# Deeper matmul run-ahead into the first expert, with the hand-over from the combine weights to the experts reordered

A Trainium2 kernel in raw Bass, reviewed for correctness before it was run.

## The reference

~~~python
import numpy as np
import jax
import jax.numpy as jnp
def _softmax(x, axis=-1):
    return jax.nn.softmax(x, axis=axis)
def _gelu(x):
    return jax.nn.gelu(x, approximate=True)
def _silu(x):
    return jax.nn.silu(x)
def _sigmoid(x):
    return jax.nn.sigmoid(x)
def _layernorm(x, axis=-1, eps=1e-05):
    m = jnp.mean(x, axis=axis, keepdims=True)
    v = jnp.var(x, axis=axis, keepdims=True)
    return (x - m) / jnp.sqrt(v + eps)
def _scatter_add(tgt, idx, src, axis=0):
    return tgt.at[idx].add(src)
def _segment_sum(src, seg, n):
    return jax.ops.segment_sum(src, seg, n)
kernel_name = 'mk_sandwich_d1_jaxref_r4_ac2704'
def setup_inputs(seed: int=0):
    np.random.seed(seed)
    _w = jnp.asarray
    def _L0_attn_setup():
        import jax, jax.numpy as jnp
        import numpy as np
        DIM = 256
        HEADS = 16
        EPS = 1e-12
        key = jax.random.key(seed)
        ks = jax.random.split(key, 6)
        b, n, dim, h = (2, 512, DIM, HEADS)
        x = jax.random.normal(ks[0], (b, n, dim), dtype=jnp.float32)
        w_qkv = jax.random.normal(ks[1], (3 * dim, dim), dtype=jnp.float32) / np.sqrt(dim)
        w_out = jax.random.normal(ks[2], (dim, dim), dtype=jnp.float32) / np.sqrt(dim)
        b_out = jax.random.normal(ks[3], (dim,), dtype=jnp.float32) * 0.02
        norm_g = jnp.ones((1, h, 1, 1), dtype=jnp.float32)
        norm_b = jnp.zeros((1, h, 1, 1), dtype=jnp.float32)
        return {'x': x, 'w_qkv': w_qkv, 'w_out': w_out, 'b_out': b_out, 'norm_g': norm_g, 'norm_b': norm_b}
    _L0_attn_in = _L0_attn_setup()
    def _L0_ffn_setup():
        import jax, jax.numpy as jnp
        import numpy as np
        B, SEQ, DIM = (2, 1024, 256)
        E, S = (8, 128)
        HID = 4 * DIM
        SCALE = DIM ** 0.5
        def rmsnorm(x, gamma):
            n = jnp.linalg.norm(x, axis=-1, keepdims=True)
            return x / jnp.maximum(n, 1e-12) * SCALE * gamma
        key = jax.random.key(seed)
        ks = jax.random.split(key, 4)
        w_init = lambda k, shape: jax.random.normal(k, shape, dtype=jnp.float32) * 0.02
        return {'x': jax.random.normal(ks[0], (B, SEQ, DIM), dtype=jnp.float32), 'norm_gamma': jnp.ones((DIM,), jnp.float32), 'slot_norm_gamma': jnp.ones((DIM,), jnp.float32), 'slot_embeds': jax.random.normal(ks[1], (E, S, DIM), dtype=jnp.float32), 'w1': w_init(ks[2], (E, DIM, HID)), 'b1': jnp.zeros((E, HID), jnp.float32), 'w2': w_init(ks[3], (E, HID, DIM)), 'b2': jnp.zeros((E, DIM), jnp.float32)}
    _L0_ffn_in = _L0_ffn_setup()
    _d = {'L0_attn_x': _L0_attn_in['x'], 'L0_attn_w_qkv': _L0_attn_in['w_qkv'], 'L0_attn_w_out': _L0_attn_in['w_out'], 'L0_attn_b_out': _L0_attn_in['b_out'], 'L0_attn_norm_g': _L0_attn_in['norm_g'], 'L0_attn_norm_b': _L0_attn_in['norm_b'], 'L0_ffn_norm_gamma': _L0_ffn_in['norm_gamma'], 'L0_ffn_slot_norm_gamma': _L0_ffn_in['slot_norm_gamma'], 'L0_ffn_slot_embeds': _L0_ffn_in['slot_embeds'], 'L0_ffn_w1': _L0_ffn_in['w1'], 'L0_ffn_b1': _L0_ffn_in['b1'], 'L0_ffn_w2': _L0_ffn_in['w2'], 'L0_ffn_b2': _L0_ffn_in['b2']}
    _x0 = _d['L0_attn_x']
    _d['L0_attn_x'] = jax.random.normal(jax.random.fold_in(jax.random.key(seed), 1), (8, 512, 256), dtype=_x0.dtype)
    del _x0
    return _d
def reference(L0_attn_x, L0_attn_w_qkv, L0_attn_w_out, L0_attn_b_out, L0_attn_norm_g, L0_attn_norm_b, L0_ffn_norm_gamma, L0_ffn_slot_norm_gamma, L0_ffn_slot_embeds, L0_ffn_w1, L0_ffn_b1, L0_ffn_w2, L0_ffn_b2):
    def _L0_attn_ref(x, w_qkv, w_out, b_out, norm_g, norm_b):
        import jax, jax.numpy as jnp
        import numpy as np
        DIM = 256
        HEADS = 16
        EPS = 1e-12
        b, n, dim = x.shape
        h = HEADS
        d = dim // h
        qkv = jnp.einsum('bnm,om->bno', x, w_qkv)
        qkv = qkv.reshape(b, n, 3, h, d)
        q, k, v = [jnp.transpose(qkv[:, :, i], (0, 2, 1, 3)) for i in range(3)]
        dots = jnp.einsum('bhid,bhjd->bhij', q, k)
        norm = jnp.sqrt(jnp.sum(dots * dots, axis=-1, keepdims=True))
        attn = dots / jnp.maximum(norm, EPS) * norm_g + norm_b
        out = jnp.einsum('bhij,bhjd->bhid', attn, v)
        out = jnp.transpose(out, (0, 2, 1, 3)).reshape(b, n, dim)
        return jnp.einsum('bnm,om->bno', out, w_out) + b_out
    def _L0_ffn_ref(x, norm_gamma, slot_norm_gamma, slot_embeds, w1, b1, w2, b2):
        import jax, jax.numpy as jnp
        import numpy as np
        B, SEQ, DIM = (2, 1024, 256)
        E, S = (8, 128)
        HID = 4 * DIM
        SCALE = DIM ** 0.5
        def rmsnorm(x, gamma):
            n = jnp.linalg.norm(x, axis=-1, keepdims=True)
            return x / jnp.maximum(n, 1e-12) * SCALE * gamma
        xn = rmsnorm(x, norm_gamma)
        sn = rmsnorm(slot_embeds, slot_norm_gamma)
        logits = jnp.einsum('bnd,esd->bnes', xn, sn)
        dispatch = jax.nn.softmax(logits, axis=1)
        b, n, e, s = logits.shape
        combine = jax.nn.softmax(logits.reshape(b, n, e * s), axis=-1)
        slots = jnp.einsum('bnd,bnes->besd', xn, dispatch)
        h = jnp.einsum('besd,edh->besh', slots, w1) + b1[None, :, None, :]
        h = jax.nn.gelu(h, approximate=False)
        eo = jnp.einsum('besh,ehd->besd', h, w2) + b2[None, :, None, :]
        eo = eo.reshape(b, e * s, DIM)
        out = jnp.einsum('bmd,bnm->bnd', eo, combine)
        return out
    x = L0_attn_x
    x = x + _layernorm(_L0_attn_ref(_layernorm(x, axis=-1), L0_attn_w_qkv, L0_attn_w_out, L0_attn_b_out, L0_attn_norm_g, L0_attn_norm_b), axis=-1)
    x = x + _layernorm(_L0_ffn_ref(_layernorm(x, axis=-1), L0_ffn_norm_gamma, L0_ffn_slot_norm_gamma, L0_ffn_slot_embeds, L0_ffn_w1, L0_ffn_b1, L0_ffn_w2, L0_ffn_b2), axis=-1)
    return x
_drawn_inputs = setup_inputs
def setup_inputs(seed=0):
    import zlib
    import numpy as np
    out = dict(_drawn_inputs(seed))
    spreads = {'L0_attn_norm_g': (1.0, 0.2),
     'L0_attn_norm_b': (0.0, 0.1),
     'L0_ffn_norm_gamma': (1.0, 0.2),
     'L0_ffn_slot_norm_gamma': (1.0, 0.2),
     'L0_ffn_b1': (0.0, 0.1),
     'L0_ffn_b2': (0.0, 0.1)}
    factors = {'L0_attn_b_out': 4.533}
    for name, (base, spread) in spreads.items():
        noise = np.random.default_rng([zlib.crc32(name.encode()), seed]).standard_normal(out[name].shape)
        drawn = base * np.exp(spread * noise) if base else spread * noise
        out[name] = jnp.asarray(drawn.astype(out[name].dtype))
    for name, factor in factors.items():
        out[name] = (out[name] * factor).astype(out[name].dtype)
    return out
~~~

## The kernel before

This version passed the check below.

Parts that the change does not touch are left out, as marked.

~~~python
from contextlib import ExitStack
import concourse.bass as bass
from concourse import mybir
from concourse.bass import ds
F32 = mybir.dt.float32
F32R = mybir.dt.float32r
ALU = mybir.AluOpType
ACT = mybir.ActivationFunctionType
AX = mybir.AxisListType
def attention_then_soft_moe(nc, x, wqkv_t, wout_t, bout, norm_g, norm_b, gamma, slot_gamma,
                            slots_in, w1, b1, w2, b2, identity, head_mask, head_pick, out):
    P = 128
    B, N, D = x.shape
    E, _, HID = w1.shape
    S = slots_in.shape[1]
    NT = N // P
    KD = D // P
    KH = HID // P
    HALVES = 2
    EH = E // HALVES
    BH = B // HALVES
    HALF = BH * S
    DZ = D + 2
    HPT = head_pick.shape[1]
    RING = 4
    XRING = 4
    LN_EPS = 1e-5
    NORM_EPS = 1e-12
    ROOT_D = float(D) ** 0.5
    PASSES = [(0, 0), (0, 1), (1, 0)]
    assert S == P and N == 512 and D == 256 and B == 8 and E == 8 and HALF == 512
    x2_dram = nc.dram_tensor("x2_scratch", [B, N, D], F32, kind="Internal").ap()
    comb_dram = nc.dram_tensor("combine_scratch", [B, E, P, N], F32, kind="Internal").ap()
# ... lines 34 to 39 left out
    with ExitStack() as ctx:
        def sem(name):
            return ctx.enter_context(nc.semaphore(name))
        def sb_in(scope):
            return lambda name, shape, dt=F32: scope.enter_context(nc.sbuf_tensor(name, shape, dt))
# ... lines 45 to 166 left out
        bank = [ctx.enter_context(nc.psum_tensor(f"bank{i}", [P, 512], F32)) for i in range(8)]
# ... lines 168 to 262 left out
        slots_in_psum = sem("slots_in_psum")
        slots_ready = sem("slots_ready")
        run_min_step = sem("run_min_step")
        min_in_psum = sem("min_in_psum")
        tok_min_ready = sem("tok_min_ready")
        diag_ready = sem("diag_ready")
        shift_in_psum = sem("shift_in_psum")
# ... lines 270 to 275 left out
        h_in_psum = sem("h_in_psum")
        h_act = sem("h_act")
        h_hi = sem("h_hi")
        h_split = sem("h_split")
# ... lines 280 to 286 left out
        comb_used = sem("comb_used")
        pad_set = sem("pad_set")
        w2_summed = sem("w2_summed")
        w2_centred = sem("w2_centred")
        b2_summed = sem("b2_summed")
        b2_centred = sem("b2_centred")
        mix_squared = sem("mix_squared")
        mix_rooted = sem("mix_rooted")
        mix_inverted = sem("mix_inverted")
        out_ready = sem("out_ready")
        end_mixed = sem("end_mixed")
        end_squared = sem("end_squared")
        end_rooted = sem("end_rooted")
        end_inverted = sem("end_inverted")
        end_ready = sem("end_ready")
        end_stored = sem("end_stored")
        N_CONSTS = 7
        N_BIAS = 2
        N_WARM = 11
        PAIRS = B // 2
        ROUND_AT = [4, 6, 10, 12]
        REST_AT = [5, 7, 12, 14]
        SUM_AT, MEAN_AT, CENTRE_AT = (3, 4), 5, (6, 8)
        BEGUN = 3
        OUT_ROW_AT = [(B - 3, 3), (B - 3, 5), (B - 2, 1), (B - 2, 3), (B - 2, 5), (B - 1, 1), (B - 1, 3), (B - 1, 5)]
        def attention_finished(eng):
            eng.wait_ge(proj_ready, B)
            eng.wait_ge(snT_ready, KD * HALVES)
        def last_front_finished(eng):
            eng.wait_ge(heads_in_psum, B)
            eng.wait_ge(xn_split, B)
        def is_batch(b, n):
            return isinstance(b, int) and b == n
        def neg_logits(b, m):
            return neg_lt0[:, m // 2, m % 2, :] if is_batch(b, 0) else neg_lt[:, m, :]
        def dispatch(b, m):
            return disp0[:, m % RING // 2, m % 2, :] if is_batch(b, 0) else disp[:, m % RING, :]
        def dispatch_cols(b, m):
            return [(neg_max0 if is_batch(b, 0) else neg_max)[:, m:m + 1],
                    (z_disp0 if is_batch(b, 0) else z_disp)[:, m:m + 1],
                    (rz_disp0 if is_batch(b, 0) else rz_disp)[:, m:m + 1]]
        def weights_finished(eng):
            eng.wait_ge(slots_ready, B * HALVES * KD)
            eng.wait_ge(comb_exp, B * E)
            for r in range(RING):
                eng.wait_ge(comb_stored[r], 16 * B * E // RING)
        def experts_finished(eng):
            eng.wait_ge(eo_steps, E * HALVES * KH)
            eng.wait_ge(eo_ready, E * HALVES)
        def alone(eng):
            eng.nop(nofuse=True)
        def x_rows(b, t, n):
            return xin[:, ds((b % XRING) * NT + t, n), :]
        def weight_half(q, n, c):
            parts, raw = ((w1_r[q], w1_raw), (w2_r[q], w2_raw))[n]
            size = raw.shape[1] // 2
            rows = slice(c * size, (c + 1) * size)
            return raw[:, rows], parts[:, 0, rows], parts[:, 1, rows]
        def eo_rows(b):
            return slots_eo[:].rearrange("p (e f) n -> p e (f n)", f=HALVES)[:, :, ds(b * D, D)]
        def rest_of_eo(eng, b, u, h):
            eng.wait_ge(eor_hi, b * HALVES + h + 1)
            if not (isinstance(b, int) and b < 2):
                eng.wait_ge(comb_used, (b - 1) * E)
            alone(eng)
            es = slice(h * EH, (h + 1) * EH)
            eng.tensor_tensor(eo_r[u][:, 1, es, 0:D], eo_rows(b)[:, es], eo_r[u][:, 0, es, 0:D].bitcast(F32),
                              ALU.subtract).then_inc(eor_split[h], 1)
        def y_of(b):
            return y[:, ds(b % 2, 1)].rearrange("p a t d -> p (a t) d")
        block = ctx.enter_context(nc.Block())
        @block.sync
        def _(sp):
            def load_x(b):
                sp.dma_start(xin[:, ds((b % XRING) * NT, NT), :], x_v[:, ds(b * NT, NT), :]).then_inc(x_loaded, 16)
            for c in range(2):
                rows = slice(c * NT // 2, (c + 1) * NT // 2)
                sp.dma_start(xin[:, rows, :], x_v[:, rows, :]).then_inc(first_loaded[c], 16)
            sp.dma_start(ident[:], identity).then_inc(ident_loaded, 16)
            wqkv_v = wqkv_t.rearrange("(k p) o -> p k o", p=P)
            sp.dma_start(wqkvT[:, :, 0:D], wqkv_v[:, :, 0:D]).then_inc(wq_loaded, 16)
            sp.dma_start(wqkvT[:, :, D:3 * D], wqkv_v[:, :, D:3 * D]).then_inc(wkv_loaded, 16)
            for c in range(2):
# ... lines 370 to 380 left out
            def store_x2(b):
                sp.wait_ge(x2_ready, (b + 1) * NT)
                sp.dma_start(x2_v[:, ds(b * NT, NT), :], proj[:]).then_inc(x2_stored, 16)
            for b in (2, 3):
                sp.wait_ge(x_loaded, 16 * (b - 1))
                load_x(b)
            sp.dma_start(b1_sb[:], b1).then_inc(bias_loaded, 16)
            sp.dma_start(b2_bc[:], b2.to_broadcast([P, E, D])).then_inc(bias_loaded, 16)
            with sp.Fori(4, B) as b:
# ... lines 390 to 393 left out
            def load_x2(b):
                sp.dma_start(x2[:], x2_v[:, ds(b * NT, NT), :]).then_inc(x2_loaded, 16)
            sp.wait_ge(x2_stored, 16 * (B - 4))
            load_x2(0)
# ... lines 398 to 404 left out
            def load_weights(e):
                sp.dma_start(w1_raw, w1_v[:, ds(e * KD, KD), :]).then_inc(w_loaded, 16)
                sp.dma_start(w2_raw, w2_v[:, ds(e * KH, KH), :]).then_inc(w_loaded, 16)
            def store_combine(b, m):
                sp.wait_ge(comb_exp, b * E + m + 1)
                sp.dma_start(comb_v[:, ds(b * E + m, 1), :], comb[:, m % RING:m % RING + 1, :])\
                    .then_inc(comb_stored[m % RING], 16)
            def reload_and_store(b):
                sp.wait_ge(y_ready, b + 1)
                load_x2(b + 1)
                for m in range(E):
                    store_combine(b - 1, m)
            with sp.Fori(1, BH) as b:
                reload_and_store(b)
            store_x2(B - 1)
            reload_and_store(BH)
            sp.wait_ge(x2_squared, B * NT)
            sp.wait_ge(x2_stored, 16 * B)
            load_weights(0)
            with sp.Fori(BH + 1, B - 1) as b:
                reload_and_store(b)
            for b in (B - 2, B - 1):
# ... lines 427 to 435 left out
            def load_combine(b, u):
                sp.dma_start(comb_in[u], comb_v[:, ds(b * E, E), :]).then_inc(comb_loaded[u], 16)
            def load_residual(b, u):
                sp.dma_start(x2_d[:, u], x2_v[:, ds(b * NT, NT), :]).then_inc(x2d_loaded[u], 16)
            def store_out(b, u):
                sp.wait_ge(out_ready, b + 1)
                sp.dma_start(out_v[:, ds(b * NT, NT), :], mix[:, u]).then_inc(out_stored[u], 16)
            load_combine(0, 0)
            sp.wait_ge(h_in_psum, E * HALVES * KH)
# ... lines 445 to 515 left out
        def _(pe):
# ... lines 517 to 579 left out
            def gram_times_q(b, first, second):
                pe.wait_ge(heads_ready, b + 1)
                if not first:
                    pe.wait_ge(oT_split, b)
                    pe.wait_ge(snT_ready, KD if second else KD * HALVES)
                for h in range(KD):
                    last = pe.matmul(bank[4 + h][:, :], heads[:, h, 0, :], qT[:, h, :], start=True, stop=True)
# ... lines 587 to 661 left out
            def transpose_y(b, u, first=False, to=6):
# ... lines 663 to 667 left out
                for k in range(KD):
                    if not first and k == 0:
                        pe.wait_ge(tok_min_ready, b - 1)
                    if not first and k == 1:
                        pe.wait_ge(comb_shifted, (b - 1) * E)
# ... lines 673 to 694 left out
            def fill_slots(b, h, k, part, first=False):
                if part == 0:
                    pe.wait_ge(disp_split, b * E + (h + 1) * EH)
                    pe.wait_ge(y_split, b * KD + k + 1)
                    if h > 0 or not first:
                        pe.wait_ge(slots_ready, (b * HALVES + h - 1) * KD + k + 1)
                n_part = len(fill_steps) // 2
                for n in range(part * n_part, (part + 1) * n_part):
# ... lines 703 to 714 left out
            def spread_shift(b, last=False):
                pe.wait_ge(diag_ready, (b + 1) * NT)
                if last:
                    pe.wait_ge(comb_shifted, b * E)
                else:
                    pe.wait_ge(yT_ready, (b + 2) * KD)
                pe.matmul(bank[7][:, :], ones_r[:], diag[:].rearrange("p t n -> p (t n)"), start=True, stop=True)\
                    .then_inc(shift_in_psum, 1)
            def leftover(b, m, first=False, last=False):
                if m == 0:
                    transpose_min(b, last)
                if m == 0 or m == 1 and not last:
                    transpose_dispatch(b, E - 2 + m, first)
                if m < 6:
# ... lines 729 to 759 left out
                for m in range(E):
                    logits(b, m, False)
                    if m == E - 1 and not last:
                        transpose_y(b + 1, 1 - u)
                    if m >= 2:
                        transpose_dispatch(b, m - 2)
                    leftover(b - 1, m, second)
                    if m >= 6:
                        fill_slots(b, 0, 0, m - 6)
            attention(B - 1, before_y=True)
            last_back_and_first_weights()
            attention_finished(pe)
            weights_of(1, 1, second=True)
            with pe.Fori(1, B // 2 - 1) as it:
                for u in range(2):
                    weights_of(2 * it + u, u)
            weights_of(B - 2, 0)
            weights_of(B - 1, 1, last=True)
            for m in range(6):
                leftover(B - 1, m, last=True)
            pe.wait_ge(logits_kept, B * E)
            pe.wait_ge(disp_split, B * E)
            def hidden(e, q, i, first):
                f, j = divmod(i, KH)
                if i == 0:
                    pe.wait_ge(w_split[0], 2 * (e + 1))
                if j == 0:
                    pe.wait_ge(sl_split, e * HALVES + f + 1)
                if i >= RING or not first:
                    pe.wait_ge(h_act, e * HALVES * KH + i - RING + 1)
                steps = [(k, a, c) for k in range(KD) for a, c in PASSES]
                for n, (k, a, c) in enumerate(steps):
                    last = pe.matmul(bank[i % RING][:, :], w1_r[q][:, a, k, j * P:(j + 1) * P], sl_r[f][:, c, k, :],
                                     start=(n == 0), stop=(n == len(steps) - 1))
                last.then_inc(h_in_psum, 1)
            def expert_out(e, q, i, first=False):
                f, j = divmod(i, KH)
                pe.wait_ge(h_split, e * HALVES * KH + i + 1)
                if i == 0:
                    pe.wait_ge(w_split[1], 2 * (e + 1))
                if j == 0 and first:
                    pe.wait_ge(slots_ready, B * HALVES * KD)
                    pe.wait_ge(comb_shifted, B * E)
                elif j == 0:
                    pe.wait_ge(eo_ready, (e - 1) * HALVES + f + 1)
                for c in range(BH):
                    for n, (a, w) in enumerate(PASSES):
                        last = pe.matmul(bank[4 + 2 * f + c // 2][:, (c % 2) * D:(c % 2 + 1) * D],
                                         act_r[:, i % RING, a, c * S:(c + 1) * S], w2_r[q][:, w, j, :],
                                         start=(j == 0 and n == 0 and c % 2 == 0), stop=(j == KH - 1 and n == 2),
                                         skip_group_check=True)
                last.then_inc(eo_steps, 1)
            def expert(e, q, first=False):
                for i in range(HALVES * KH):
                    hidden(e, q, i, first)
                    if first:
                        if i >= 3:
                            expert_out(e, q, i - 3, first)
                        if i == HALVES * KH - 1:
                            expert_out(e, q, i - 2, first)
                    elif i >= 2:
                        expert_out(e, q, i - 2, first)
                    elif not first:
                        expert_out(e - 1, 1 - q, HALVES * KH - 2 + i)
            expert(0, 0, first=True)
            with pe.Fori(0, E // 2 - 1) as it:
                expert(2 * it + 1, 1)
                expert(2 * it + 2, 0)
            expert(E - 1, 1)
            for i in range(2):
                expert_out(E - 1, 1, HALVES * KH - 2 + i)
            def combine(b, u, last=False):
                if not (isinstance(b, int) and b < 2):
                    pe.wait_ge(out_ready, b - 1)
                tail = 2 if last else 0
                order = [(m, t) for m in range(E - tail) for t in range(NT)]
                order += [(m, t) for t in range(NT) for m in range(E - tail, E)]
                for m, t in order:
                    if t == 0 and m % EH == 0:
                        pe.wait_ge(eor_split[m // EH], b + 1)
                    if t == 0:
                        pe.wait_ge(comb_split, b * E + m + 1)
                    for n, (i, j) in enumerate(PASSES):
                        done = pe.matmul(bank[4 * u + t][:, 0:DZ], comb_r[:, m % RING, i, t * P:(t + 1) * P],
                                         eo_r[u][:, j, m, :], start=(m == 0 and n == 0),
                                         stop=(m == E - 1 and n == 2))
                    if last and m == E - 1:
                        done.then_inc(end_mixed, 1)
                    elif t == NT - 1 and m < E - tail:
                        done.then_inc(comb_used, 1)
            pe.wait_ge(h_act, E * HALVES * KH)
            pe.wait_ge(eo_padded, 1)
            combine(0, 0)
# ... lines 853 to 861 left out
        def _(sc):
            act_fn = nc.scalar.activation
            def square_slots(begin, end):
                sc.wait_ge(se_loaded, 16)
                for e in range(begin, end):
                    if e:
                        sc.wait_ge(se_squared, e)
                    act_fn(se_sq[:], se[:, e, :], ACT.Square, bias=zero_col[:], accum_out=se_sum[:, e:e + 1])\
                        .then_inc(se_squared, 1)
            def root_slots():
                sc.wait_ge(se_squared, E)
                act_fn(se_scale[:], se_sum[:], ACT.Sqrt, bias=zero_col[:]).then_inc(se_rooted, 1)
            def round_slots(h):
                for k in range(KD):
                    sc.wait_ge(seT_in_psum, h * KD + k + 1)
                    act_fn(snT[:, 0, k, h * EH * S:(h + 1) * EH * S], bank[4 + k][:, :], ACT.Copy,
                           scale=both_gam[:, k:k + 1]).then_inc(snT_hi, 1)
            def root_first():
                half = NT // 2
                sc.wait_ge(half_aggr, 1)
                act_fn(rstd[:, 0:half], mv[:, 0:half, 1], ACT.Sqrt, bias=eps_ln[:]).then_inc(half_std, 1)
                sc.wait_ge(x_aggr, 1)
                act_fn(rstd[:, half:NT], mv[:, half:NT, 1], ACT.Sqrt, bias=eps_ln[:]).then_inc(x_std, 1)
            def round_first():
                half = NT // 2
# ... lines 887 to 890 left out
            def root_x(b):
                sc.wait_ge(x_aggr, b + 1)
                act_fn(rstd[:], mv[:, :, 1], ACT.Sqrt, bias=eps_ln[:]).then_inc(x_std, 1)
            def round_xn(b):
                sc.wait_ge(xn_ready, b + 1)
# ... lines 896 to 922 left out
            def root_norm(b):
                sc.wait_ge(norm_clamped, b + 1)
                act_fn(nrm[:], nrm[:], ACT.Sqrt, bias=zero_col[:]).then_inc(norm_rooted, 1)
            def round_oT(b, first):
                if not first:
# ... lines 928 to 943 left out
            def root_proj(b, first=False):
                sc.wait_ge(p_squared, (b + 1) * NT)
                if not first:
                    sc.wait_ge(x2_ready, b * NT)
                act_fn(rstd2[:], proj_sq[:], ACT.Sqrt, bias=eps_ln[:], scale=1.0 / D).then_inc(p_std, 1)
            def square_x2(b, begin, end):
                for t in range(begin, end):
# ... lines 951 to 958 left out
                    act_fn(squares[:], proj[:, t, :], ACT.Square, scale=-1.0,
                           bias=mv_x[:, ds(at, 1), 0:1].rearrange("p a c -> p (a c)"),
                           accum_out=x2_sq[:, ds(at, 1)]).then_inc(x2_squared, 1)
            def mean_out_weights():
                sc.wait_ge(wout_loaded, 16)
# ... lines 964 to 1054 left out
            def exp_dispatch(b, m, first):
# ... lines 1056 to 1059 left out
                act_fn(dispatch(b, m), neg_logits(b, m), ACT.Exp, bias=least, scale=-1.0,
                       accum_out=total).then_inc(disp_exp, 1)
            def round_dispatch(b, m, first):
                sc.wait_ge(dispT_in_psum, b * E + m + 1)
                h = m // EH
# ... lines 1065 to 1072 left out
            def keep_slots(b, h, k):
                sc.wait_ge(slots_in_psum, (b * HALVES + h) * KD + k + 1)
                alone(sc)
                dst = slots_eo[:, h * EH * HALVES:(h + 1) * EH * HALVES, :].rearrange("p (e f) n -> p e (f n)", f=HALVES)
                at = b * S + b // BH * (KD * HALF - BH * S) + k * HALF
                act_fn(dst[:, :, ds(at, S)], bank[4 + k][:, :].rearrange("p (e s) -> p e s", e=EH), ACT.Copy,
                       scale=gam[:, k:k + 1]).then_inc(slots_ready, 1)
            def exp_combine(b, m):
                sc.wait_ge(comb_shifted, b * E + m + 1)
                act_fn(comb[:, m % RING, :], comb[:, m % RING, :], ACT.Exp, bias=zero_col[:], scale=-1.0)\
                    .then_inc(comb_exp, 1)
            def sum_out_rows(j):
                if j == 0:
                    sc.wait_ge(w_loaded, 32)
                else:
                    sc.wait_ge(w2_summed, j)
                act_fn(w2_row[:], w2_raw[:, j, :], ACT.Copy, scale=1.0 / D, accum_out=w2_mean[:, j:j + 1])\
                    .then_inc(w2_summed, 1)
            def last_back_and_first_weights():
# ... lines 1092 to 1101 left out
                for m in range(2, E):
                    exp_dispatch(0, m, True)
                    if m >= 3:
                        round_dispatch(0, m - 3, True)
                    if m == 5:
                        round_y(0, 0, True)
                    if m == 6:
                        round_yT(1, first=True)
                        round_y(0, 1, True)
                round_dispatch(0, E - 3, True)
            def weights_of(b, second=False, last=False):
                for m in range(E):
                    if is_batch(b, 2) and m % 2:
                        square_proj(B - 1, begin=m // 2, end=m // 2 + 1)
                    if is_batch(b, 4) and m < NT:
                        square_x2(B - 1, m, m + 1)
                    if is_batch(b, b) and (b, m) in OUT_ROW_AT:
                        sum_out_rows(OUT_ROW_AT.index((b, m)))
                    if m % 2 == 0:
# ... lines 1121 to 1126 left out
                    if m < 2:
                        round_dispatch(b - 1, E - 2 + m, second)
                    if is_batch(b, 3) and m == 0:
                        root_proj(B - 1)
                    if is_batch(b, 5) and m == 0:
                        root_x2(B - 1, B)
                    exp_dispatch(b, m, False)
                    if m >= 2:
                        round_dispatch(b, m - 2, False)
                    exp_combine(b - 1, m)
            last_back_and_first_weights()
            weights_of(1, second=True)
            for b in range(2, B - 1):
                weights_of(b)
            weights_of(B - 1, last=True)
            def round_weights(e, q, n, c):
                sc.wait_ge(w_loaded, 32 * (e + 1))
                if n == 1:
                    sc.wait_ge(w2_centred, e * HALVES + KH + c - 1)
                raw, hi, lo = weight_half(q, n, c)
                act_fn(hi, raw, ACT.Copy).then_inc(w_hi[n], 1)
            sc.wait_ge(logits_in_psum, B * E)
            sc.wait_ge(y_split, B * KD)
            round_dispatch(B - 1, E - 2, False)
            keep_slots(B - 1, 0, 0)
            round_weights(0, 0, 0, 0)
            round_dispatch(B - 1, E - 1, False)
            round_weights(0, 0, 0, 1)
            exp_combine(B - 1, 0)
            keep_slots(B - 1, 0, 1)
            exp_combine(B - 1, 1)
            exp_combine(B - 1, 2)
            sc.wait_ge(slots_in_psum, (B - 1) * HALVES * KD + KD)
            round_weights(0, 0, 1, 0)
            exp_combine(B - 1, 3)
            round_weights(0, 0, 1, 1)
            keep_slots(B - 1, 1, 0)
            for m in range(4, E):
                exp_combine(B - 1, m)
            def activate(e, i, first):
                n = e * HALVES * KH + i
                sc.wait_ge(h_in_psum, n + 1)
                if i == 0 and first:
                    sc.wait_ge(bias_loaded, 16 * N_BIAS)
                if i >= 2 or not first:
                    sc.wait_ge(h_split, n - 1)
                alone(sc)
                act_fn(act[:, i % 2, :], bank[i % RING][:, :], ACT.Gelu, bias=b1_sb[:, ds(e * KH + i % KH, 1)])\
                    .then_inc(h_act, 1)
                sc.wait_ge(h_act, n + 1)
                if i >= RING or not first:
                    sc.wait_ge(eo_steps, n - RING + 1)
                act_fn(act_r[:, i % RING, 0, :], act[:, i % 2, :], ACT.Copy).then_inc(h_hi, 1)
            def round_combine(b, u, m, first=False):
                if m == 0:
                    sc.wait_ge(comb_loaded[u], 16 * (b // 2 + 1))
                if m >= RING or not first:
                    sc.wait_ge(comb_used, b * E + m - RING + 1)
                act_fn(comb_r[:, m % RING, 0, :], comb_in[u][:, m, :], ACT.Copy).then_inc(comb_hi, 1)
            def round_eo(b, u, h):
                if not (isinstance(b, int) and b < 2):
                    sc.wait_ge(comb_used, (b - 1) * E)
                alone(sc)
                es = slice(h * EH, (h + 1) * EH)
                act_fn(eo_r[u][:, 0, es, 0:D], eo_rows(b)[:, es], ACT.Copy).then_inc(eor_hi, 1)
            def expert(e, q, first=False, last=False):
                for i in range(HALVES * KH):
                    activate(e, i, first)
                    if first and i == 0:
                        keep_slots(B - 1, 1, 1)
                    if i == ROUND_AT[0] and not last:
                        if not first:
                            sc.wait_ge(eo_steps, e * HALVES * KH)
                        else:
                            weights_finished(sc)
                    if i in ROUND_AT and not last:
# ... lines 1203 to 1216 left out
            def square_mix(b, u, t):
                sc.wait_ge(comb_used, (b + 1) * E)
                act_fn(squared[:, t, :], bank[4 * u + t][:, 0:DZ], ACT.Square, bias=zero_col[:],
                       accum_out=mix_sq[:, u, t:t + 1]).then_inc(mix_squared, 1)
            def root_mix(b, u):
                sc.wait_ge(mix_squared, (b + 1) * NT)
                if not (isinstance(b, int) and b < 2):
                    sc.wait_ge(out_ready, b - 1)
                act_fn(rstd_d[:, u, :], mix_sq[:, u, :], ACT.Sqrt, bias=zero_col[:], scale=1.0 / D)                    .then_inc(mix_rooted, 1)
            def combine(b, u, first=False, last=False):
                for m in range(BEGUN if first else 0, E):
                    round_combine(b, u, m, first)
                    if m == 1 and not first:
# ... lines 1230 to 1248 left out
            for t in range(NT):
                sc.wait_ge(end_mixed, t + 1)
                act_fn(squared[:, t, :], bank[4 + t][:, 0:DZ], ACT.Square, bias=zero_col[:],
                       accum_out=mix_sq[:, 1, t:t + 1]).then_inc(end_squared, 1)
                sc.wait_ge(end_squared, t + 1)
# ... lines 1254 to 1256 left out
        def _(dve):
# ... lines 1258 to 1269 left out
            def scale_slots():
# ... lines 1271 to 1276 left out
                v.reciprocal(se_scale[:], se_scale[:]).then_inc(se_step, 1)
            def rest_of_slots(h):
                for k in range(KD):
                    dve.wait_ge(snT_hi, h * KD + k + 1)
# ... lines 1281 to 1343 left out
            def norm_x(b, begin=0, end=NT):
# ... lines 1345 to 1351 left out
                if end == NT:
                    last.then_inc(xn_ready, 1)
                    v.tensor_copy(mv_x[:, ds(b * NT, NT), :], mv[:]).then_inc(x_mean_kept, 1)
            def rest_of_xn(b):
                dve.wait_ge(xn_hi, b + 1)
# ... lines 1357 to 1532 left out
            def fold_min(b, m, first):
# ... lines 1534 to 1542 left out
                v.tensor_tensor(run_min[:], before, neg_logits(b, m), ALU.min).then_inc(run_min_step, 1)
            def shift_combine(b, m, first=False):
                if m == 0:
                    dve.wait_ge(shift_in_psum, b + 1)
# ... lines 1547 to 1559 left out
            def shift_of_tokens(b, first):
                dve.wait_ge(min_in_psum, b + 1)
                v.tensor_reduce(tok_min[:], bank[6][:, :].rearrange("p (t n) -> p t n", t=NT), AX.X, ALU.min)\
                    .then_inc(tok_min_ready, 1)
                dve.wait_ge(tok_min_ready, b + 1)
                if not first:
                    dve.wait_ge(shift_in_psum, b)
# ... lines 1567 to 1608 left out
            def weights_of(b, second=False, last=False):
                invert_sum(b - 1, E - 1)
                shift_of_tokens(b - 1, second)
                rest_of_dispatch(b - 1, E - 2)
                shift_combine(b - 1, 0, second)
                for m in range(E):
                    keep_logits(b, m, False)
# ... lines 1616 to 1622 left out
                    if m + 1 < E:
                        shift_combine(b - 1, m + 1, second)
                    if second and m == 3:
                        scale_y(1, B // 2, B - 1)
                    if is_batch(b, 3) and m >= NT:
                        add_proj(B - 1, m - NT, m - NT + 1)
                    if is_batch(b, 5) and m == 4:
                        scale_y(2, B - 1, B)
                    if m:
# ... lines 1632 to 1641 left out
                weights_of(b)
            dve.wait_ge(y_scaled, 3)
            weights_of(B - 2)
            weights_of(B - 1, last=True)
            def rest_of_weights(e, q, n, c):
                raw, hi, lo = weight_half(q, n, c)
                dve.wait_ge(w_hi[n], 2 * e + c + 1)
                v.tensor_tensor(lo, raw, hi.bitcast(F32), ALU.subtract).then_inc(w_split[n], 1)
            def round_slots(e, f, first=False):
                if first:
                    dve.wait_ge(logits_in_psum, B * E)
                else:
                    dve.wait_ge(h_in_psum, e * HALVES * KH - (HALVES - 1 - f) * KH)
                v.tensor_copy(sl_r[f][:, 0], slots_of(e, f)).then_inc(sl_hi, 1)
            def rest_of_slots(e, f):
                dve.wait_ge(sl_hi, e * HALVES + f + 1)
                v.tensor_tensor(sl_r[f][:, 1], slots_of(e, f), sl_r[f][:, 0].bitcast(F32), ALU.subtract)\
                    .then_inc(sl_split, 1)
            def slots_of(e, f):
                return slots_eo[:, ds(e * HALVES + f, 1), :].rearrange("p a (k n) -> p (a k) n", k=KD)
            def split_slots(e, f, first=False):
                round_slots(e, f, first)
                rest_of_slots(e, f)
            invert_sum(B - 1, E - 1)
            shift_of_tokens(B - 1, False)
            rest_of_dispatch(B - 1, E - 2)
            rest_of_dispatch(B - 1, E - 1)
            shift_combine(B - 1, 0)
            shift_combine(B - 1, 1)
            dve.wait_ge(slots_ready, BH * HALVES * KD)
            round_slots(0, 0, first=True)
            shift_combine(B - 1, 2)
            rest_of_slots(0, 0)
            shift_combine(B - 1, 3)
            rest_of_weights(0, 0, 0, 0)
            shift_combine(B - 1, 4)
            rest_of_weights(0, 0, 0, 1)
            for m in range(5, E):
                shift_combine(B - 1, m)
            for c in range(2):
                rest_of_weights(0, 0, 1, c)
            def rest_of_act(e, i):
                n = e * HALVES * KH + i
                dve.wait_ge(h_hi, n + 1)
                v.tensor_tensor(act_r[:, i % RING, 1, :], act[:, i % 2, :], act_r[:, i % RING, 0, :].bitcast(F32),
                                ALU.subtract).then_inc(h_split, 1)
            def keep_eo(e, f):
                dve.wait_ge(eo_steps, (e * HALVES + f + 1) * KH)
                dve.wait_ge(b2_centred, 2)
                for c in range(BH // 2):
                    last = v.tensor_tensor(slots_eo[:, ds(e * HALVES + f, 1), c * 2 * D:(c + 1) * 2 * D]
                                           .rearrange("p a (c d) -> p (a c) d", d=D),
                                           bank[4 + 2 * f + c][:, :].rearrange("p (c d) -> p c d", d=D),
                                           b2_bc[:, ds(e, 1), :].to_broadcast([P, 2, D]), ALU.add)
                last.then_inc(eo_ready, 1)
            def pad_eo(u):
                dve.wait_ge(pad_set, 3)
                v.tensor_copy(eo_r[u][:, :, :, D:DZ], pad_r[:].unsqueeze(2).to_broadcast([P, 2, E, 2]))\
                    .then_inc(eo_padded, 1)
            def rest_of_combine(b, u, m):
                dve.wait_ge(comb_hi, b * E + m + 1)
                v.tensor_tensor(comb_r[:, m % RING, 1, :], comb_in[u][:, m, :], comb_r[:, m % RING, 0, :].bitcast(F32),
# ... lines 1704 to 1716 left out
            def centre_bias(c, step):
                es = slice(c * EH, (c + 1) * EH)
                if step == 0:
                    dve.wait_ge(bias_loaded, 16 * N_BIAS)
                    v.tensor_reduce(b2_mean[:, es], b2_bc[:, es], AX.X, ALU.add).then_inc(b2_summed, 1)
                else:
                    dve.wait_ge(b2_summed, 3)
                    v.tensor_tensor(b2_bc[:, es], b2_bc[:, es], b2_mean[:, es].unsqueeze(2).to_broadcast([P, EH, D]),
# ... lines 1725 to 1740 left out
            def expert(e, q, first=False, last=False):
                if not first:
                    split_slots(e, 1)
                for i in range(HALVES * KH):
                    rest_of_act(e, i)
                    if first and i == BEGUN:
                        dve.wait_ge(slots_ready, (B - 1) * HALVES * KD + KD)
                        split_slots(0, 1, True)
                    if not last:
# ... lines 1750 to 1756 left out
                    if i in REST_AT and not last:
                        rest_of_weights(e + 1, 1 - q, *divmod(REST_AT.index(i), 2))
                    if i == KH + 3 and not last:
                        split_slots(e + 1, 0)
# ... lines 1761 to 1810 left out
def kernel(L0_attn_x, L0_attn_w_qkv, L0_attn_w_out, L0_attn_b_out, L0_attn_norm_g, L0_attn_norm_b,
# ... lines 1812 to 1816 left out
    P = 128
    x = np.asarray(L0_attn_x)
    D = x.shape[2]
# ... lines 1820 to 1843 left out
    args = {k: nc.dram_tensor(f"in_{k}", a.shape, mybir.dt.from_np(a.dtype), kind="ExternalInput").ap()
            for k, a in arrays.items()}
    out = nc.dram_tensor("out_0", x.shape, F32, kind="ExternalOutput").ap()
# ... lines 1847 to 1850 left out
~~~

## The change

The change lets the tensor engine start more of the first expert's hidden matmuls before the first output matmul, whose inputs and banks become free late. It borrows bank 6 as a fifth hidden bank for one block of expert 0 and moves expert 0's output steps back by one position. On the scalar and vector engines, the last dispatch rounding, the first slot split and the first w1 split move earlier, so the opening matmuls can begin sooner.

~~~diff
--- before.py
+++ after.py
@@ -307,8 +307,9 @@
         ROUND_AT = [4, 6, 10, 12]
         REST_AT = [5, 7, 12, 14]
         SUM_AT, MEAN_AT, CENTRE_AT = (3, 4), 5, (6, 8)
         BEGUN = 3
+        AHEAD = 5
         OUT_ROW_AT = [(B - 3, 3), (B - 3, 5), (B - 2, 1), (B - 2, 3), (B - 2, 5), (B - 1, 1), (B - 1, 3), (B - 1, 5)]
         def attention_finished(eng):
             eng.wait_ge(proj_ready, B)
             eng.wait_ge(snT_ready, KD * HALVES)
@@ -341,8 +342,12 @@
             parts, raw = ((w1_r[q], w1_raw), (w2_r[q], w2_raw))[n]
             size = raw.shape[1] // 2
             rows = slice(c * size, (c + 1) * size)
             return raw[:, rows], parts[:, 0, rows], parts[:, 1, rows]
+        def hidden_bank(e, i):
+            if is_batch(e, 0):
+                return bank[6] if i == AHEAD - 1 else bank[(i - (i >= AHEAD)) % RING]
+            return bank[i % RING]
         def eo_rows(b):
             return slots_eo[:].rearrange("p (e f) n -> p e (f n)", f=HALVES)[:, :, ds(b * D, D)]
         def rest_of_eo(eng, b, u, h):
             eng.wait_ge(eor_hi, b * HALVES + h + 1)
@@ -780,17 +785,21 @@
             pe.wait_ge(logits_kept, B * E)
             pe.wait_ge(disp_split, B * E)
             def hidden(e, q, i, first):
                 f, j = divmod(i, KH)
+                if first and i == AHEAD - 1:
+                    pe.wait_ge(tok_min_ready, B)
                 if i == 0:
                     pe.wait_ge(w_split[0], 2 * (e + 1))
                 if j == 0:
                     pe.wait_ge(sl_split, e * HALVES + f + 1)
-                if i >= RING or not first:
-                    pe.wait_ge(h_act, e * HALVES * KH + i - RING + 1)
+                if first and i >= AHEAD:
+                    pe.wait_ge(h_act, i - RING + (i > 2 * RING))
+                elif not first:
+                    pe.wait_ge(h_act, e * HALVES * KH + i - RING + 2)
                 steps = [(k, a, c) for k in range(KD) for a, c in PASSES]
                 for n, (k, a, c) in enumerate(steps):
-                    last = pe.matmul(bank[i % RING][:, :], w1_r[q][:, a, k, j * P:(j + 1) * P], sl_r[f][:, c, k, :],
+                    last = pe.matmul(hidden_bank(e, i)[:, :], w1_r[q][:, a, k, j * P:(j + 1) * P], sl_r[f][:, c, k, :],
                                      start=(n == 0), stop=(n == len(steps) - 1))
                 last.then_inc(h_in_psum, 1)
             def expert_out(e, q, i, first=False):
                 f, j = divmod(i, KH)
@@ -812,12 +821,13 @@
             def expert(e, q, first=False):
                 for i in range(HALVES * KH):
                     hidden(e, q, i, first)
                     if first:
-                        if i >= 3:
-                            expert_out(e, q, i - 3, first)
+                        if i >= AHEAD - 1:
+                            expert_out(e, q, i - AHEAD + 1, first)
                         if i == HALVES * KH - 1:
-                            expert_out(e, q, i - 2, first)
+                            for n in range(i - AHEAD + 2, i - 1):
+                                expert_out(e, q, n, first)
                     elif i >= 2:
                         expert_out(e, q, i - 2, first)
                     elif not first:
                         expert_out(e - 1, 1 - q, HALVES * KH - 2 + i)
@@ -1148,10 +1158,10 @@
             sc.wait_ge(logits_in_psum, B * E)
             sc.wait_ge(y_split, B * KD)
             round_dispatch(B - 1, E - 2, False)
             keep_slots(B - 1, 0, 0)
+            round_dispatch(B - 1, E - 1, False)
             round_weights(0, 0, 0, 0)
-            round_dispatch(B - 1, E - 1, False)
             round_weights(0, 0, 0, 1)
             exp_combine(B - 1, 0)
             keep_slots(B - 1, 0, 1)
             exp_combine(B - 1, 1)
@@ -1170,9 +1180,9 @@
                     sc.wait_ge(bias_loaded, 16 * N_BIAS)
                 if i >= 2 or not first:
                     sc.wait_ge(h_split, n - 1)
                 alone(sc)
-                act_fn(act[:, i % 2, :], bank[i % RING][:, :], ACT.Gelu, bias=b1_sb[:, ds(e * KH + i % KH, 1)])\
+                act_fn(act[:, i % 2, :], hidden_bank(e, i)[:, :], ACT.Gelu, bias=b1_sb[:, ds(e * KH + i % KH, 1)])\
                     .then_inc(h_act, 1)
                 sc.wait_ge(h_act, n + 1)
                 if i >= RING or not first:
                     sc.wait_ge(eo_steps, n - RING + 1)
@@ -1662,22 +1672,21 @@
             def split_slots(e, f, first=False):
                 round_slots(e, f, first)
                 rest_of_slots(e, f)
             invert_sum(B - 1, E - 1)
+            dve.wait_ge(slots_ready, BH * HALVES * KD)
+            round_slots(0, 0, first=True)
             shift_of_tokens(B - 1, False)
             rest_of_dispatch(B - 1, E - 2)
             rest_of_dispatch(B - 1, E - 1)
             shift_combine(B - 1, 0)
             shift_combine(B - 1, 1)
-            dve.wait_ge(slots_ready, BH * HALVES * KD)
-            round_slots(0, 0, first=True)
+            rest_of_slots(0, 0)
             shift_combine(B - 1, 2)
-            rest_of_slots(0, 0)
+            rest_of_weights(0, 0, 0, 0)
             shift_combine(B - 1, 3)
-            rest_of_weights(0, 0, 0, 0)
-            shift_combine(B - 1, 4)
             rest_of_weights(0, 0, 0, 1)
-            for m in range(5, E):
+            for m in range(4, E):
                 shift_combine(B - 1, m)
             for c in range(2):
                 rest_of_weights(0, 0, 1, c)
             def rest_of_act(e, i):
~~~

## The check

The check is the build for the chip, then a run in the instruction-level simulator with its race detector on. The run must end, and the outputs must be finite and agree with the reference within bounds. The ways it can end:

A. it passes
B. a data race: two accesses to the same memory (SBUF, PSUM or DRAM) that nothing orders, a PSUM bank conflict among them
C. a semaphore race: a wait that different increments can meet, or an increment or clear that is not ordered with a wait and can change what the wait sees
D. deadlock or hang: instructions wait on each other for ever, whether the build finds the cycle, the simulator stops, or the run times out
E. NaN or inf turns up in an output or on the way
F. wrong values: finite, but they differ from the reference by more than the check allows
G. a read of memory that was never written or still holds another tile's data, or an access out of bounds
H. the build refuses the kernel: no space, an operand or instruction that the hardware rules do not allow, or a check of the builder such as low-precision accumulation
I. the chip stops the program with an error

## The review, before the run

**Hidden banks in expert 0.** `hidden_bank` gives i=0..3 banks 0..3, i=4 bank 6, then `(i-1)%4`: i=5..8 use banks 0..3, 9..12 banks 0..3, 13..15 banks 0..2. The previous reader of each bank is activation 0..3 for i=5..8, then activation i-4. The wait `i - RING + (i > 2 * RING)` gives 1,2,3,4 for i=5..8 and 6,7,...,12 for i=9..15. Each value is exactly the index of the needed activation plus one. ACT calls the same helper, so writer and reader agree on the bank.

**Crossing into expert 1.** Banks 0,1,2 were last filled by i=13,14,15 and bank 3 by i=12. The new wait `e*16 + i - 2` gives 14,15,16,17, against a need of 14,15,16,13. For later experts it is one stricter than necessary. It cannot add a cycle: PE has already issued `expert_out(i-3)`, whose `h_split` wait implies the same `h_act` count. At i=0..2 the matching outputs are 13, 14 and 15 of the previous expert.

**Bank 6.** Its latest tenants are the transposed y and the transposed minimum. The last reader is the reduce in `shift_of_tokens(B-1)`, which increments `tok_min_ready`. DVE calls it once per batch, so `pe.wait_ge(tok_min_ready, B)` is met only after the eighth read. The next writer is `expert_out(0, q, 8)`, issued after `hidden(12)`, which waited for `h_act >= 9`. Activation 4 has read the bank by then. Bank 7 keeps its `comb_shifted` guard, and banks 4 and 5 keep `slots_ready`.

**Output order and act_r.** Outputs 0..11 follow hidden 4..15. `range(12, 14)` adds 12 and 13, and expert 1 issues 14 and 15, so each runs once. ACT's rounding of block i waits for output i-4, which PE issues just after hidden i. Hidden i never waits for that rounding. `keep_eo(0, 0)` needs output 7, now after `hidden(11)`, which needs only activation 7. Even right after `rest_of_act(0, 7)`, its wait on `eo_steps` would be satisfiable.

**sl_split.** `hidden(8)` needs a count of 2. DVE produces it after `rest_of_act(0, 3)`, before anything that depends on `hidden(8)`.

**ACT reorder.** `round_dispatch(B-1, E-1)` now precedes the first `round_weights`. PE reads no w1 part until `hidden(0)`, so the last dispatch transpose cannot depend on the moved rounding. The weight write only gets later.

**DVE reorder.** `round_slots(0, 0)` waits for `slots_ready >= 16` (batches 0..3) and all 64 logits. Both were reached before this point, since `keep_logits` has consumed every logit. It reads the f=0 slots of expert 0, while the outstanding `keep_slots` of later batches write f=1 columns. Moving `rest_of_weights(0,0,0,*)` ahead by one `shift_combine` adds waits on `w_hi[0]` only. ACT reaches those roundings before `exp_combine(B-1, 0)`, without needing any of the delayed shifts. `shift_of_tokens` still precedes every consumer of the shift.

**Least trusted place.** The early `round_slots(0, 0)` deserves it. It lost the ordering it used to inherit from `shift_of_tokens`, `rest_of_dispatch` and the first two shifts. If `sl_r[0]` shared storage with something read after the logits, this would race. The allocation is not shown. The explicit guard `dve.wait_ge(logits_in_psum, B * E)` indicates storage last read by the logits. The two `sl_r` halves total 16 KiB per partition, the same as a high/low pair of the normalised slots with KD × E × S columns. That fits the guard.

**Other checks.** Each hidden group fills a whole bank with its own start and stop, in line with the PSUM page's one-bank rule and its clearing of written bits over the bank. Shapes, dtypes and arithmetic are unchanged. `is_batch(e, 0)` is false for loop expressions and for `E - 1`, so only expert 0 uses the special map.

Chances: A 0.87, B 0.06, C 0.01, D 0.03, E 0.005, F 0.015, G 0.005, H 0.005, I 0.00.

Forecast: A

## The result

The version passed the check.

## An earlier try

An earlier version of this change failed with a data race:

~~~text
PsumBankConflict: PSUM bank conflict (core 0): PE WRITE(bank0) and the earlier Activation READ(bank0) both use PSUM bank 0, partitions 0-31, and nothing orders them: the earlier instruction is Activation instruction #468 and engine PE is only synchronized with Activation instructions through #466. Two engines may not access one 2048-byte PSUM bank within the same 32-partition quadrant at the same time, reads included and whether or not their bytes overlap (here partitions 0-127 on Activation and 0-127 on PE): the bank is one single-ported RAM per partition and the hardware does not arbitrate. On trn2 the NEFF runs to completion and NRT reports TRAINIUM_NC_ERROR_TYPE_PSUM_COLLISION (NRT_EXEC_COMPLETED_WITH_ERR, code 1004), a colliding read can return corrupted data and a colliding Activation or DVE write is mostly dropped; measured for every pairing of a PE write, an Activation read or write and a DVE read or write in one block, clean across quadrants and across banks. Order the two with a semaphore wait, or put them on different banks. (neuron-cc's scheduler fences such pairs, in a pass concourse does not run; Tile serializes the accesses to each PSUM bank.)
[cut]
~~~

From that version to this one:

~~~diff
--- before.py
+++ after.py
@@ -339,19 +339,19 @@
         def x_rows(b, t, n):
             return xin[:, ds((b % XRING) * NT + t, n), :]
         def weight_half(q, n, c):
             parts, raw = ((w1_r[q], w1_raw), (w2_r[q], w2_raw))[n]
             size = raw.shape[1] // 2
             rows = slice(c * size, (c + 1) * size)
             return raw[:, rows], parts[:, 0, rows], parts[:, 1, rows]
         def hidden_bank(e, i):
             if is_batch(e, 0):
-                return bank[6] if i == AHEAD - 1 else bank[(i - i // AHEAD) % RING]
+                return bank[6] if i == AHEAD - 1 else bank[(i - (i >= AHEAD)) % RING]
             return bank[i % RING]
         def eo_rows(b):
             return slots_eo[:].rearrange("p (e f) n -> p e (f n)", f=HALVES)[:, :, ds(b * D, D)]
         def rest_of_eo(eng, b, u, h):
             eng.wait_ge(eor_hi, b * HALVES + h + 1)
             if not (isinstance(b, int) and b < 2):
                 eng.wait_ge(comb_used, (b - 1) * E)
             alone(eng)
             es = slice(h * EH, (h + 1) * EH)
@@ -787,21 +787,21 @@
             def hidden(e, q, i, first):
                 f, j = divmod(i, KH)
                 if first and i == AHEAD - 1:
                     pe.wait_ge(tok_min_ready, B)
                 if i == 0:
                     pe.wait_ge(w_split[0], 2 * (e + 1))
                 if j == 0:
                     pe.wait_ge(sl_split, e * HALVES + f + 1)
                 if first and i >= AHEAD:
-                    pe.wait_ge(h_act, i - RING)
+                    pe.wait_ge(h_act, i - RING + (i > 2 * RING))
                 elif not first:
-                    pe.wait_ge(h_act, e * HALVES * KH + i - RING + 1)
+                    pe.wait_ge(h_act, e * HALVES * KH + i - RING + 2)
                 steps = [(k, a, c) for k in range(KD) for a, c in PASSES]
                 for n, (k, a, c) in enumerate(steps):
                     last = pe.matmul(hidden_bank(e, i)[:, :], w1_r[q][:, a, k, j * P:(j + 1) * P], sl_r[f][:, c, k, :],
                                      start=(n == 0), stop=(n == len(steps) - 1))
                 last.then_inc(h_in_psum, 1)
             def expert_out(e, q, i, first=False):
                 f, j = divmod(i, KH)
                 pe.wait_ge(h_split, e * HALVES * KH + i + 1)
                 if i == 0:
~~~

## Which parts matter

Each of these was run through the same check:

- the change without its part at lines 788 to 792 (from `if i >= RING or not first:`) of the kernel before: failed with a data race ("PsumBankConflict: PSUM bank conflict (core 0): Activation READ(bank0) and the earlier PE WRITE(bank0) both use PSUM bank 0, partitions 0-31, and nothing orders them: the earlier instruction is PE instruction #2233 and engine Activation is only synchronized with PE instructions through #2179. Two engines may not access one 2048-byte PSUM bank within the same 32-partition quadrant at the same time, reads included and whether or not their bytes overlap (here partitions 0-127 on PE and 0-127 on Activation): the bank is one single-ported RAM per partition and")
- the change without its part at lines 1666 to 1679 (from `shift_of_tokens(B - 1, False)`) of the kernel before: passed the check

## Why

Expert 0 now spreads its hidden blocks over banks 0 to 3 plus one visit to bank 6. It holds because PE writes and ACT reads through the same `hidden_bank(e, i)`, and each PE wait counts at least as far as the last reader of the bank about to be filled.

**Reusing banks 0 to 3.** `bank[(i - (i >= AHEAD)) % RING]` puts i=5..8 on banks 0..3, i=9..12 on 0..3 again and i=13..15 on 0..2. Blocks 5..8 need activations 0..3, so counts 1..4. Blocks 9..15 need activations 5..11, so counts 6..12. `pe.wait_ge(h_act, i - RING + (i > 2 * RING))` gives exactly these.

From i=9 the extra one is essential. Just before `hidden(9)`, PE issued `expert_out(0, 0, 4)`, whose `h_split` wait proves only activations 0..4.

**What the earlier try shows.** It waited for `i - RING`, which is 5 at i=9, while bank 0 was last read by activation 5, which needs 6. Its map `(i - i // AHEAD) % RING` also put i=9 and i=10 both on bank 0. For i=10 the wait gave 6 where activation 9 needs 10.

The report names a PE write and an ACT read on bank 0, with ACT #468 against an order reaching #466. A gap of two fits the Gelu of the next activation. It is too small for activation 9 seen from `hidden(10)`, where at least four Gelu and three Copy instructions lie past the last ordered Copy. `hidden(9)` is the first write lacking order, but the report does not name the trip. The repair changed the map and two waits together; each alone was not run.

**Writer and reader on one map.** One run left out the new wait and the new bank in the matmul. PE then kept `bank[i % RING]` while ACT used `hidden_bank`, and a conflict on bank 0 followed.

The numbers fit activation 5 reading bank 0 against `hidden(8)` writing it. A hidden block is 6 matmuls and an output step 12. From the end of `hidden(5)` to the end of `hidden(8)` is 12+6+12+6+12+6 = 54, the gap between #2179 and #2233 if waits take no number. That run does not test the wait apart from the bank.

**Crossing into expert 1.** The wait is now `e * HALVES * KH + i - RING + 2`: 14, 15, 16 for i=0..2, exactly what banks 0..2 need. PE has by then issued output steps 13, 14 and 15 of expert 0, whose `h_split` waits prove the same counts. The old `+ 1` would therefore seem covered anyway; not run.

**Bank 6.** `pe.wait_ge(tok_min_ready, B)` places the write of i=4 after DVE's last reduction from bank 6. The next tenant is `expert_out(0, 0, 8)`, issued after `hidden(12)`, which waits for 9 activations. Dropping the `tok_min_ready` wait would remove this explicit order against DVE, though the `diag_ready` wait in `spread_shift` may already cover it; not run.

**Output steps.** Steps 0..11 follow blocks 4..15, `range(i - AHEAD + 2, i - 1)` adds 12 and 13, and expert 1 issues 14 and 15. ACT's Copy of block i waits for step i-4, which PE issues right after `hidden(i)`, and `hidden(i)` does not wait for that Copy. No cycle forms.

**The DVE order.** With the old order restored the check also passes, so correctness does not rest on the move. The new order passes in the full version. Why `sl_r[0]` may be written that early rests partly on an allocation not printed. The ACT move was not run alone.

## On a chip

The pass shows that the modelled semaphores order these bank accesses; no chip run is shown, so the gain in time and the behaviour on silicon stay open. By the Trainium skill's "PSUM — Partial Sum Buffer" page, the hardware does not arbitrate a same-bank, same-quadrant collision, so on a chip these reads are protected only by semaphore waits, such as those on `h_act`, `h_split` and `tok_min_ready`.

## The review in hindsight

The forecast of A was right. The deciding step was listing the bank of every block and its previous reader, then comparing `i - RING + (i > 2 * RING)` with that reader: "1,2,3,4 for i=5..8 and 6,7,...,12 for i=9..15". The earlier try failed on that arithmetic. The same check would have shown 5 against a needed 6 at i=9, and two adjacent blocks on bank 0.

"ACT calls the same helper, so writer and reader agree on the bank" closed the other place that a run confirms: with PE left on the old map and wait, the conflict appears.

The review put its least trust in the early `round_slots(0, 0)`. The pass agrees that it is safe, and the run with the old DVE order passes as well, so neither order fails. The reasoning there inferred shared storage from sizes and from the `logits_in_psum` guard, and said that the allocation was not shown. The note that the new wait across experts adds no cycle, since PE has already issued an output step with an equal `h_split` wait, is also correct. No real flaw is found.

## What to carry to other kernels

When a ring of PSUM banks gains a detour, write out the bank of every trip and the trip that last used it, then compare each wait with that trip's index plus one; a constant offset can be right before the ring wraps and one short after. Route the writer and the reader through one function, and check that adjacent trips do not land on one bank. Look for the last reader or writer of a borrowed bank on every engine, since two engines in one bank and quadrant at the same time conflict even when their bytes do not overlap.
